# Feed-forward bias folded into the gate and expert weights by shifting the second layer norm by one

A Trainium2 kernel in raw Bass, reviewed for correctness before it was run.

## The reference

~~~python
import numpy as np
import jax
import jax.numpy as jnp
def _softmax(x, axis=-1):
    return jax.nn.softmax(x, axis=axis)
def _gelu(x):
    return jax.nn.gelu(x, approximate=True)
def _silu(x):
    return jax.nn.silu(x)
def _sigmoid(x):
    return jax.nn.sigmoid(x)
def _layernorm(x, axis=-1, eps=1e-05):
    m = jnp.mean(x, axis=axis, keepdims=True)
    v = jnp.var(x, axis=axis, keepdims=True)
    return (x - m) / jnp.sqrt(v + eps)
def _scatter_add(tgt, idx, src, axis=0):
    return tgt.at[idx].add(src)
def _segment_sum(src, seg, n):
    return jax.ops.segment_sum(src, seg, n)
kernel_name = 'mk_lm_tower_d1_tok_ids1024_r4_67f6c7'
def setup_inputs(seed: int=0):
    np.random.seed(seed)
    _w = jnp.asarray
    def _rec_inputs():
        import jax
        import jax.numpy as jnp
        _rk = jax.random.key(seed)
        x = jax.random.randint(jax.random.fold_in(_rk, 1), (64, 128), 0, 12564, jnp.int32)
        return x
    x = _rec_inputs()
    def _L0_tok_setup():
        import jax, jax.numpy as jnp
        import numpy as np
        VOCAB, DIM, N_DOM, EXP = (50257, 256, 8, 32)
        B, S = (4, 1024)
        key = jax.random.key(seed)
        k1, k2, k3, k4, k5, k6 = jax.random.split(key, 6)
        token_ids = jax.random.randint(k1, (B, S), 0, VOCAB, dtype=jnp.int32)
        dom = jax.random.randint(k2, (VOCAB,), 0, N_DOM, dtype=jnp.int32)
        routed = jax.random.uniform(k3, (VOCAB,)) < 0.2
        domain_map = jnp.where(routed, dom, jnp.int32(-1))
        emb_table = jax.random.normal(k4, (VOCAB, DIM), dtype=jnp.float32) * 0.02
        lim_e = 0.1 * np.sqrt(6.0 / (DIM + EXP))
        lim_p = 0.1 * np.sqrt(6.0 / (EXP + DIM))
        W_exp = jax.random.uniform(k5, (N_DOM, EXP, DIM), minval=-lim_e, maxval=lim_e, dtype=jnp.float32)
        W_proj = jax.random.uniform(k6, (N_DOM, DIM, EXP), minval=-lim_p, maxval=lim_p, dtype=jnp.float32)
        return {'token_ids': token_ids, 'domain_map': domain_map, 'emb_table': emb_table, 'W_exp': W_exp, 'W_proj': W_proj}
    _L0_tok_all = _L0_tok_setup()
    _L0_tok_in = {k: v for k, v in _L0_tok_all.items() if k in ('domain_map', 'emb_table', 'W_exp', 'W_proj')}
    del _L0_tok_all
    def _L0_attn_setup():
        import jax, jax.numpy as jnp
        import numpy as np
        import math
        D_MODEL = 256
        N_HEADS = 16
        D_HEAD = D_MODEL // N_HEADS
        WINDOW_LEN = 128
        DILATION = 4
        SEQ = 768
        BATCH = 1
        def _causal_windowed_bias(seq_len):
            idx = jnp.arange(seq_len)
            diff = idx[:, None] - idx[None, :]
            allowed = (diff >= 0) & (diff // DILATION < WINDOW_LEN) & (diff % DILATION == 0)
            return jnp.where(allowed, 0.0, -jnp.inf).astype(jnp.float32)
        key = jax.random.key(seed)
        ks = jax.random.split(key, 10)
        def xavier(k, shape):
            fan_out, fan_in = shape
            lim = math.sqrt(6.0 / (fan_in + fan_out))
            return jax.random.uniform(k, shape, jnp.float32, -lim, lim)
        return {'x': jax.random.normal(ks[0], (SEQ, BATCH, D_MODEL), jnp.float32), 'beta': 0.1 * jax.random.normal(ks[1], (N_HEADS,), jnp.float32), 'Wq': xavier(ks[2], (D_MODEL, D_MODEL)), 'bq': jnp.zeros((D_MODEL,), jnp.float32), 'Wk': xavier(ks[3], (D_MODEL, D_MODEL)), 'bk': jnp.zeros((D_MODEL,), jnp.float32), 'Wv': xavier(ks[4], (D_MODEL, D_MODEL)), 'bv': jnp.zeros((D_MODEL,), jnp.float32), 'Wo': xavier(ks[5], (D_MODEL, D_MODEL)), 'bo': jnp.zeros((D_MODEL,), jnp.float32)}
    _L0_attn_all = _L0_attn_setup()
    _L0_attn_in = {k: v for k, v in _L0_attn_all.items() if k in ('beta', 'Wq', 'bq', 'Wk', 'bk', 'Wv', 'bv', 'Wo', 'bo')}
    del _L0_attn_all
    def _L0_ffn_setup():
        import jax, jax.numpy as jnp
        import numpy as np
        B, S, H, E = (8, 1024, 256, 8)
        key = jax.random.key(seed)
        k1, k2, k3 = jax.random.split(key, 3)
        x = jax.random.normal(k1, (B, S, H), dtype=jnp.float32)
        Wg = jax.random.normal(k2, (H, E), dtype=jnp.float32) * (1.0 / np.sqrt(H))
        bg = jnp.zeros((E,), dtype=jnp.float32)
        We = jax.random.normal(k3, (H, H), dtype=jnp.float32) * (1.0 / np.sqrt(H))
        be = jnp.zeros((H,), dtype=jnp.float32)
        return {'x': x, 'Wg': Wg, 'bg': bg, 'We': We, 'be': be}
    _L0_ffn_all = _L0_ffn_setup()
    _L0_ffn_in = {k: v for k, v in _L0_ffn_all.items() if k in ('Wg', 'bg', 'We', 'be')}
    del _L0_ffn_all
    return {'x': x, 'L0_tok_domain_map': _L0_tok_in['domain_map'], 'L0_tok_emb_table': _L0_tok_in['emb_table'], 'L0_tok_W_exp': _L0_tok_in['W_exp'], 'L0_tok_W_proj': _L0_tok_in['W_proj'], 'L0_attn_beta': _L0_attn_in['beta'], 'L0_attn_Wq': _L0_attn_in['Wq'], 'L0_attn_bq': _L0_attn_in['bq'], 'L0_attn_Wk': _L0_attn_in['Wk'], 'L0_attn_bk': _L0_attn_in['bk'], 'L0_attn_Wv': _L0_attn_in['Wv'], 'L0_attn_bv': _L0_attn_in['bv'], 'L0_attn_Wo': _L0_attn_in['Wo'], 'L0_attn_bo': _L0_attn_in['bo'], 'L0_ffn_Wg': _L0_ffn_in['Wg'], 'L0_ffn_bg': _L0_ffn_in['bg'], 'L0_ffn_We': _L0_ffn_in['We'], 'L0_ffn_be': _L0_ffn_in['be']}
def reference(x, L0_tok_domain_map, L0_tok_emb_table, L0_tok_W_exp, L0_tok_W_proj, L0_attn_beta, L0_attn_Wq, L0_attn_bq, L0_attn_Wk, L0_attn_bk, L0_attn_Wv, L0_attn_bv, L0_attn_Wo, L0_attn_bo, L0_ffn_Wg, L0_ffn_bg, L0_ffn_We, L0_ffn_be):
    import jax
    import jax.numpy as jnp
    def _L0_tok_ref(token_ids, domain_map, emb_table, W_exp, W_proj):
        import jax, jax.numpy as jnp
        import numpy as np
        VOCAB, DIM, N_DOM, EXP = (50257, 256, 8, 32)
        B, S = (4, 1024)
        base = emb_table[token_ids]
        dom = domain_map[token_ids]
        out = base
        n_domains = W_exp.shape[0]
        for d in range(n_domains):
            mask = (dom == d)[..., None].astype(base.dtype)
            expanded = jnp.einsum('bsd,ed->bse', base, W_exp[d])
            corr = jnp.einsum('bse,de->bsd', expanded, W_proj[d])
            out = out + 0.1 * corr * mask
        return out
    def _L0_attn_ref(x, beta, Wq, bq, Wk, bk, Wv, bv, Wo, bo):
        import jax, jax.numpy as jnp
        import numpy as np
        import math
        D_MODEL = 256
        N_HEADS = 16
        D_HEAD = D_MODEL // N_HEADS
        WINDOW_LEN = 128
        DILATION = 4
        SEQ = 768
        BATCH = 1
        def _causal_windowed_bias(seq_len):
            idx = jnp.arange(seq_len)
            diff = idx[:, None] - idx[None, :]
            allowed = (diff >= 0) & (diff // DILATION < WINDOW_LEN) & (diff % DILATION == 0)
            return jnp.where(allowed, 0.0, -jnp.inf).astype(jnp.float32)
        s, b, d = x.shape
        def split_heads(t):
            return t.reshape(s, b, N_HEADS, D_HEAD).transpose(1, 2, 0, 3)
        q = split_heads(x @ Wq.T + bq)
        k = split_heads(x @ Wk.T + bk)
        v = split_heads(x @ Wv.T + bv)
        q = q / (math.sqrt(D_HEAD) * jnp.exp(beta)[None, :, None, None])
        bias = _causal_windowed_bias(s)
        scores = jnp.einsum('bhsd,bhtd->bhst', q, k) + bias
        attn = jax.nn.softmax(scores, axis=-1)
        ctx = jnp.einsum('bhst,bhtd->bhsd', attn, v)
        ctx = ctx.transpose(2, 0, 1, 3).reshape(s, b, d)
        return ctx @ Wo.T + bo
    def _L0_ffn_ref(x, Wg, bg, We, be):
        import jax, jax.numpy as jnp
        import numpy as np
        B, S, H, E = (8, 1024, 256, 8)
        b, s, h = x.shape
        tokens = x.reshape(-1, h)
        logits = tokens @ Wg + bg
        probs = jax.nn.softmax(logits, axis=1)
        best = jnp.argmax(logits, axis=1)
        best_p = jnp.take_along_axis(probs, best[:, None], axis=1)[:, 0]
        expert_out = tokens @ We + be
        out = expert_out * best_p[:, None]
        return out.reshape(b, s, h)
    h = _L0_tok_ref(x, L0_tok_domain_map, L0_tok_emb_table, L0_tok_W_exp, L0_tok_W_proj)
    h = h + _L0_attn_ref(_layernorm(h, axis=-1), L0_attn_beta, L0_attn_Wq, L0_attn_bq, L0_attn_Wk, L0_attn_bk, L0_attn_Wv, L0_attn_bv, L0_attn_Wo, L0_attn_bo)
    h = h + _L0_ffn_ref(_layernorm(h, axis=-1), L0_ffn_Wg, L0_ffn_bg, L0_ffn_We, L0_ffn_be)
    return h
_drawn_inputs = setup_inputs
def setup_inputs(seed=0):
    import zlib
    import numpy as np
    out = dict(_drawn_inputs(seed))
    spreads = {'L0_attn_bq': (0.0, 0.1),
     'L0_attn_bk': (0.0, 0.8),
     'L0_attn_bv': (0.0, 0.1),
     'L0_attn_bo': (0.0, 0.1),
     'L0_ffn_bg': (0.0, 0.369),
     'L0_ffn_be': (0.0, 0.1)}
    factors = {'L0_tok_W_exp': 8.0, 'L0_tok_W_proj': 8.0}
    for name, (base, spread) in spreads.items():
        noise = np.random.default_rng([zlib.crc32(name.encode()), seed]).standard_normal(out[name].shape)
        drawn = base * np.exp(spread * noise) if base else spread * noise
        out[name] = jnp.asarray(drawn.astype(out[name].dtype))
    for name, factor in factors.items():
        out[name] = (out[name] * factor).astype(out[name].dtype)
    return out
~~~

## The kernel before

This version passed the check below.

Parts that the change does not touch are left out, as marked.

~~~python
import concourse.bass as bass
from concourse import mybir
from contextlib import ExitStack
FP32 = mybir.dt.float32
BF16 = mybir.dt.bfloat16
FP32R = mybir.dt.float32r
INT32 = mybir.dt.int32
ALU = mybir.AluOpType
ACT = mybir.ActivationFunctionType
AX = mybir.AxisListType
SEQ, BATCH = 64, 128
DIM = 256
VOCAB = 50257
N_DOM, EXPAND = 8, 32
HEADS, D_HEAD = 16, 16
DILATION = 4
N_EXP = 8
LN_EPS = 1e-5
TOKENS = SEQ * BATCH
TILE = 128
CHUNK = 2 * TILE
N_CHUNK = TOKENS // CHUNK
BLOCK = 32
BLOCKS = TILE // BLOCK
HALVES = DIM // 128
QUAD_HEADS = HEADS // 4
C_IDENT, C_MASK, C_SLOT, C_DOMAIN, C_END = 0, 128, 160, 164, 166
# ... lines 28 to 33 left out
IDS_LAG, LAST_LAG = -2, 5
LOOP_FROM, LOOP_TO = 10, 30
def run_steps(engine, step):
# ... lines 37 to 43 left out
    for n in range(LOOP_TO, N_CHUNK + LAST_LAG):
        peeled(n)
def is_first(c):
    return isinstance(c.k, int) and c.k == 0
def wait_past(engine, sem, count):
    if not isinstance(count, int) or count > 0:
        engine.wait_ge(sem, count)
def at_most_all(count, per_chunk=1):
    return min(count, per_chunk * N_CHUNK) if isinstance(count, int) else count
def build_lm_tower(nc, ids, domain_map, emb_table, w_exp, w_proj, wq, wk, wv, wo, bo, wg, bg, we, be,
                   columns, consts, out):
    ctx = ExitStack()
    with ctx:
        def sb(name, shape, dt=FP32):
            return ctx.enter_context(nc.sbuf_tensor(name, shape, dt))
        def sem(name):
            return ctx.enter_context(nc.semaphore(name))
        const_sb = sb("const_sb", [128, C_END])
        ident = const_sb[:, C_IDENT:C_IDENT + 128]
        causal = const_sb[:, C_MASK:C_MASK + BLOCK]
        slot_mask = const_sb[:, C_SLOT:C_SLOT + 4]
        row_domain = const_sb[:, C_DOMAIN:C_DOMAIN + 2]
        ident_bf = sb("ident_bf", [128, 128], BF16)
        ones_bf = sb("ones_bf", [128, 128], BF16)
        w_exp_sb = sb("w_exp_sb", [128, HALVES, DIM])
        w_proj_sb = sb("w_proj_sb", [128, HALVES, DIM])
        wq_sb = sb("wq_sb", [128, HALVES, DIM])
        wk_sb = sb("wk_sb", [128, HALVES, DIM])
        wv_sb = sb("wv_sb", [128, HALVES, DIM])
        wo_sb = sb("wo_sb", [128, HALVES, DIM])
        wf_sb = sb("wf_sb", [128, HALVES, DIM + N_EXP])
        columns_sb = sb("columns_sb", [128, 4, HALVES])
        bq_sb, bk_sb, bv_sb, beta_sb = (columns_sb[:, n, :] for n in range(4))
        q_scale = sb("q_scale", [128, HALVES])
        q_bias = sb("q_bias", [128, HALVES])
        N_BIAS = 2 * DIM + N_EXP
        parts_of = {name: [sb(f"{name}_{part}", [128, HALVES, width], FP32R) for part in ("hi", "lo")]
                    for name, width in (("w_exp", DIM), ("w_proj", DIM), ("wq", DIM), ("wk", DIM), ("wv", DIM), ("wo", DIM), ("wf", DIM + N_EXP))}
        bias_row = sb("bias_row", [1, N_BIAS])
        bias_rest = sb("bias_rest", [1, N_BIAS])
        bias_rest2 = sb("bias_rest2", [1, N_BIAS])
        bo_sb = sb("bo_sb", [128, DIM])
        bias_parts = sb("bias_parts", [128, N_BIAS], BF16)
        minus_half = sb("minus_half", [128, 2])
        minus_one = sb("minus_one", [128, 2])
        eps = sb("eps", [128, 2])
        def pair(name, shape, dt=FP32):
            return [sb(f"{name}{p}", shape, dt) for p in range(2)]
        id_sb = pair("id_sb", [128, 2], INT32)
        dom_int = pair("dom_int", [128, 2], INT32)
        dom_bf = pair("dom_bf", [128, 2], BF16)
        def four(name, shape, dt=FP32):
            return [sb(f"{name}{p}", shape, dt) for p in range(4)]
        base = pair("base", [128, 2, DIM])
        base_hi = pair("base_hi", [128, HALVES, CHUNK], FP32R)
        base_lo = pair("base_lo", [128, HALVES, CHUNK], FP32R)
        dom_row = pair("dom_row", [128, CHUNK])
        expert_t = pair("expert_t", [128, HALVES, CHUNK])
# ... lines 102 to 114 left out
        probs = pair("probs", [128, 16, BLOCK])
        probs_t = [[sb(f"probs_t{p}{t}", [128, 16, BLOCK]) for t in range(2)] for p in range(2)]
        score_max = pair("score_max", [128, 16])
        prob_inv = pair("prob_inv", [128, 2, HEADS])
# ... lines 119 to 122 left out
        xn2 = pair("xn2", [128, 2, DIM])
        xn2_hi = pair("xn2_hi", [128, HALVES, CHUNK], FP32R)
        xn2_lo = pair("xn2_lo", [128, HALVES, CHUNK], FP32R)
        out_sb = pair("out_sb", [128, 2, DIM])
        gate_max = pair("gate_max", [128, 2])
        gate_shift = pair("gate_shift", [128, 2, N_EXP])
        gate_exp = pair("gate_exp", [128, 2, N_EXP])
        gate_sum = pair("gate_sum", [128, 2])
        gate_best = pair("gate_best", [128, 2])
        ln = []
        for w in (1, 2):
            ln.append(dict(
                raw=pair(f"ln{w}_raw", [128, 2, 6]), stat=pair(f"ln{w}_stat", [128, 2, 2]),
                var=pair(f"ln{w}_var", [128, 2]), rstd=pair(f"ln{w}_rstd", [128, 2]),
                mr=pair(f"ln{w}_mr", [128, 2]), shift=pair(f"ln{w}_shift", [128, 2])))
        ps = ctx.enter_context(nc.psum_tensor("ps", [128, 8, 512], FP32))
        def halves(bank):
            return ps[:, bank, :].rearrange("p (a n) -> p a n", a=2)
        ps_ctx = ps[:, 0:2, 0:HEADS * (D_HEAD + 1)].rearrange("p t (m e) -> p t m e", m=HEADS)
        ps_bo, ps_wo_bv = ps[:, 0, 0:DIM], ps[0:1, 1, 0:DIM]
        ps_ctx_t, ps_xn2_t = halves(0), halves(1)
        ps_base_t, ps_attn = halves(2), halves(2)
        ps_k = halves(3)
        ps_scores = [ps[:, bank, :].rearrange("p (m t) -> p m t", t=BLOCK) for bank in (3, 2)]
        ps_ffn = ps[:, 4:6, 0:DIM + N_EXP]
        ps_dom, ps_expert = ps[:, 4, 0:CHUNK], halves(5)
        ps_v = halves(6)
        ps_q, ps_xn1_t, ps_tok = halves(7), halves(7), halves(7)
        s_consts, s_wexp, s_wproj, s_qkvw, s_wof, s_rows, s_columns = (
            sem(n) for n in ("consts_in", "wexp_in", "wproj_in", "qkv_weights_in", "wo_wffn_in", "bias_rows_in",
                             "columns_in"))
        s_passed = sem("passed")
        s_setup_v, s_setup_g, s_setup_a, s_setup_p = (sem(n) for n in ("setup_vector", "setup_pool", "setup_act",
                                                                       "setup_pe"))
        v_diag_cleared, weights_hi, weights_lo = (sem(n) for n in ("v_diag_cleared", "weights_hi", "weights_lo"))
# ... lines 158 to 160 left out
        base_turned, dom_spread, expert_done, tok_done, xn1_turned = (
            sem(n) for n in ("base_turned", "dom_spread", "expert_done", "tok_done", "xn1_turned"))
        q_done, k_done, v_done, ctx_done, ctx_turned, attn_done, xn2_turned, ffn_done = (
            sem(n) for n in ("q_done", "k_done", "v_done", "ctx_done", "ctx_turned", "attn_done", "xn2_turned",
                             "ffn_done"))
        scores_done, scores_masked, max_done, scores_shifted, exp_done, probs_turned = (
                [sem(f"{n}{t}") for t in range(2)]
# ... lines 168 to 192 left out
        def _(sp):
# ... lines 194 to 205 left out
            for w, dst in ((wq, wq_sb), (wk, wk_sb), (wv, wv_sb)):
                sp.dma_start(dst[:, :, :], w.rearrange("(a p) m -> p a m", p=128)).then_inc(s_qkvw, 16)
            sp.dma_start(wo_sb[:, :, :], wo.rearrange("(a p) m -> p a m", p=128)).then_inc(s_wof, 16)
            sp.dma_start(wf_sb[:, :, 0:DIM], we.rearrange("(a p) m -> p a m", p=128)).then_inc(s_wof, 16)
            sp.dma_start(wf_sb[:, :, DIM:], wg.rearrange("(a p) m -> p a m", p=128)).then_inc(s_wof, 16)
            for b, at, n in ((bo, 0, DIM), (be, DIM, DIM), (bg, 2 * DIM, N_EXP)):
                sp.dma_start(bias_row[0:1, at:at + n], b.rearrange("(a n) -> a n", a=1)).then_inc(s_rows, 16)
            def step(chunk_of):
                if (c := chunk_of(IDS_LAG)) is not None:
# ... lines 215 to 223 left out
        def _(pool):
# ... lines 225 to 242 left out
            def layernorm_scalars(w, c):
                L, p = ln[w], c.par
                pool.wait_ge(ln_stat[w], c.k + 1)
                wait_past(pool, xn1_saved if w == 0 else xn2_saved, c.k - 1)
                pool.tensor_tensor(L["var"][p][:, :], L["stat"][p][:, :, 1], eps[:, :], ALU.add)\
                    .then_inc(ln_var[w], 1)
                pool.wait_ge(ln_var[w], c.k + 1)
                pool.tensor_tensor(L["rstd"][p][:, :], L["var"][p][:, :], minus_half[:, :], ALU.pow)\
                    .then_inc(ln_rstd[w], 1)
                pool.wait_ge(ln_rstd[w], c.k + 1)
                pool.tensor_tensor(L["mr"][p][:, :], L["stat"][p][:, :, 0], L["rstd"][p][:, :], ALU.mult)\
                    .then_inc(ln_mr[w], 1)
                pool.wait_ge(ln_mr[w], c.k + 1)
                pool.tensor_tensor(L["shift"][p][:, :], L["mr"][p][:, :], minus_one[:, :], ALU.mult)\
                    .then_inc(ln_shift[w], 1)
            def save_expert_lo(c):
                pool.wait_ge(expert_hi_saved, c.k + 1)
                wait_past(pool, tok_done, c.k - 1)
                pool.tensor_tensor(expert_lo[c.par][:, :, :], expert_t[c.par][:, :, :],
                                   expert_hi[c.par][:, :, :].bitcast(FP32), ALU.subtract)\
                    .then_inc(expert_lo_saved, 1)
            def add_output_bias(c):
                pool.wait_ge(h1_saved, c.k + 1)
                if is_first(c):
                    pool.wait_ge(s_setup_a, 2)
                wait_past(pool, h2_saved, c.k - 3)
                pool.tensor_tensor(h1_bo[c.quad][:, :, :], h1[c.quad][:, :, :],
                                   bo_sb[:, :].unsqueeze(1).to_broadcast([128, 2, DIM]), ALU.add)\
                    .then_inc(h1_bo_saved, 1)
            def shift_scores(c, t):
                pool.wait_ge(max_done[t], c.k + 1)
                wait_past(pool, exp_done[t], c.k)
                pool.tensor_tensor(shifted[t][:, :, :], scores[t][:, :, :],
                                   score_max[t][:, :].unsqueeze(2).to_broadcast([128, 16, BLOCK]),
                                   ALU.subtract).then_inc(scores_shifted[t], 1)
            for tile, value in ((minus_half, -0.5), (minus_one, -1.0), (eps, LN_EPS)):
                pool.memset(tile[:, :], value).then_inc(s_setup_g, 1)
            pool.wait_ge(s_setup_g, 3)
            def step(chunk_of):
                if (c := chunk_of(4)) is not None:
                    shift_scores(c, 0)
                if (c := chunk_of(1)) is not None:
                    cast_domains(c)
                if (c := chunk_of(4)) is not None:
                    add_output_bias(c)
                    shift_scores(c, 1)
                if (c := chunk_of(2)) is not None:
                    layernorm_scalars(0, c)
                if (c := chunk_of(0)) is not None:
                    gather(c)
# ... lines 293 to 298 left out
        def _(act):
            act.wait_ge(s_columns, 16)
            act.activation(q_scale[:, :], beta_sb[:, :], ACT.Exp, scale=-1.0).then_inc(s_setup_a, 1)
            def round_weights(names, sbs, arrived, count):
                act.wait_ge(arrived, count)
                for name, w_sb in zip(names, sbs):
                    act.activation(parts_of[name][0][:, :, :], w_sb[:, :, :], ACT.Copy).then_inc(weights_hi, 1)
            round_weights(("w_exp",), (w_exp_sb,), s_wexp, 16)
            round_weights(("w_proj",), (w_proj_sb,), s_wproj, 16)
            def save_domains(c):
                act.wait_ge(dom_spread, c.k + 1)
                wait_past(act, expert_masked, c.k - 1)
                act.activation(dom_row[c.par][:, :], ps_dom, ACT.Copy).then_inc(dom_saved, 1)
            def normalise(w, c, src, dst, saved, turned):
                L, p = ln[w], c.par
                act.wait_ge(ln_shift[w], c.k + 1)
                wait_past(act, turned, c.k - 1)
                for t in range(2):
                    last = act.activation(dst[p][:, t, :], src[:, t, :], ACT.Identity,
                                          scale=L["rstd"][p][:, t:t + 1], bias=L["shift"][p][:, t:t + 1])
                last.then_inc(saved, 1)
            def save_hi(c, psum, hi, produced, saved, used):
# ... lines 321 to 328 left out
            def save_output_bias():
                act.wait_ge(s_setup_p, 2)
                act.activation(bo_sb[:, :], ps_bo, ACT.Copy).then_inc(s_setup_a, 1)
            def gate_exponentials(c):
                act.wait_ge(gate_shifted, c.k + 1)
# ... lines 334 to 343 left out
            def save_q(c):
                act.wait_ge(q_done, c.k + 1)
                if is_first(c):
                    act.wait_ge(s_setup_v, 3)
                for t in range(2):
                    wait_past(act, scores_done[t], c.k - 1)
# ... lines 350 to 368 left out
            def step(chunk_of):
# ... lines 370 to 377 left out
                if (c := chunk_of(0)) is not None:
                    save_domains(c)
                    if is_first(c):
                        round_weights(("wq", "wk", "wv"), (wq_sb, wk_sb, wv_sb), s_qkvw, 16 * 3)
                if (c := chunk_of(5)) is not None:
                    save_hi(c, ps_xn2_t, xn2_hi, xn2_turned, xn2_hi_saved, ffn_done)
                if (c := chunk_of(3)) is not None:
                    exponentials(c, 0)
# ... lines 386 to 388 left out
                if (c := chunk_of(1)) is not None:
                    normalise(0, c, h1[c.quad], xn1, xn1_saved, xn1_turned)
                if (c := chunk_of(0)) is not None:
                    save_expert_hi(c)
                if (c := chunk_of(1)) is not None:
                    save_hi(c, ps_xn1_t, xn1_hi, xn1_turned, xn1_hi_saved, v_done)
                if (c := chunk_of(2)) is not None:
                    save_v_diagonal(c)
                if (c := chunk_of(5)) is not None:
                    gate_exponentials(c)
                if (c := chunk_of(1)) is not None:
                    if is_first(c):
                        round_weights(("wo", "wf"), (wo_sb, wf_sb), s_wof, 16 * 3)
                        save_output_bias()
            run_steps(act, step)
        @block.vector
        def _(dve):
            dve.wait_ge(s_consts, 16)
            dve.tensor_copy(ident_bf[:, :], ident)
            dve.memset(ones_bf[:, :], 1.0)
            dve.memset(bias_parts[:, :], 0.0).then_inc(s_setup_v, 1)
            dve.wait_ge(s_setup_a, 1)
            dve.tensor_scalar(q_scale[:, :], q_scale[:, :], float(D_HEAD) ** -0.5, None, ALU.mult)\
               .then_inc(s_setup_v, 1)
            dve.wait_ge(s_setup_v, 2)
            dve.tensor_tensor(q_bias[:, :], bq_sb[:, :], q_scale[:, :], ALU.mult).then_inc(s_setup_v, 1)
            def split_biases():
                dve.wait_ge(s_setup_p, 1)
                dve.wait_ge(s_rows, 16 * 3)
                dve.tensor_tensor(bias_row[0:1, 0:DIM], ps_wo_bv, bias_row[0:1, 0:DIM], ALU.add)\
                   .then_inc(s_setup_v, 1)
                dve.wait_ge(s_setup_v, 4)
                dve.tensor_copy(bias_parts[0:1, :], bias_row[0:1, :]).then_inc(s_setup_v, 1)
                dve.wait_ge(s_setup_v, 5)
                dve.tensor_tensor(bias_rest[0:1, :], bias_row[0:1, :], bias_parts[0:1, :], ALU.subtract)\
                   .then_inc(s_setup_v, 1)
                dve.wait_ge(s_setup_v, 6)
                dve.tensor_copy(bias_parts[32:33, :], bias_rest[0:1, :])
                dve.tensor_copy(bias_row[0:1, :].bitcast(BF16)[:, 0:N_BIAS], bias_rest[0:1, :])\
                   .then_inc(s_setup_v, 1)
                dve.wait_ge(s_setup_v, 7)
                dve.tensor_tensor(bias_rest2[0:1, :], bias_rest[0:1, :],
                                  bias_row[0:1, :].bitcast(BF16)[:, 0:N_BIAS], ALU.subtract)\
                   .then_inc(s_setup_v, 1)
                dve.wait_ge(s_setup_v, 8)
                dve.tensor_copy(bias_parts[64:65, :], bias_rest2[0:1, :]).then_inc(s_setup_v, 1)
            def split_weights(names, sbs, done_before):
                for n, (name, w_sb) in enumerate(zip(names, sbs)):
                    hi, lo = parts_of[name]
                    dve.wait_ge(weights_hi, done_before + n + 1)
                    dve.tensor_tensor(lo[:, :, :], w_sb[:, :, :], hi[:, :, :].bitcast(FP32), ALU.subtract)\
                       .then_inc(weights_lo, 1)
            def clear_v_diagonal(p):
                dve.memset(v_diag[p][:, :, :, :, :, :], 0.0).then_inc(v_diag_cleared, 1)
                dve.wait_ge(v_diag_cleared, 2 * p + 1)
                for u in range(4):
                    last = dve.memset(v_diag[p][32 * u:32 * u + 32, :, :, u, D_HEAD, :], 1.0)
                last.then_inc(v_diag_cleared, 1)
            clear_v_diagonal(0)
            split_weights(("w_exp",), (w_exp_sb,), 0)
            def save_lo(c, psum, hi, lo, hi_saved, saved, used):
                dve.wait_ge(hi_saved, c.k + 1)
                wait_past(dve, used, c.k - 1)
                dve.tensor_tensor(lo[c.par][:, :, :], psum, hi[c.par][:, :, :].bitcast(FP32), ALU.subtract)\
                   .then_inc(saved, 1)
            def statistics(w, c, src):
                L, p = ln[w], c.par
                dve.wait_ge(h1_saved if w == 0 else h2_saved, c.k + 1)
                wait_past(dve, ln_shift[w], c.k - 1)
                for t in range(2):
                    last = dve.bn_stats(L["raw"][p][:, t, :], src[:, t, :])
# ... lines 460 to 465 left out
            def mask_experts(c):
# ... lines 467 to 469 left out
                for a in range(HALVES):
                    last = dve.scalar_tensor_tensor(expert_t[c.par][:, a, :], dom_row[c.par][:, :],
                                                    row_domain[:, a:a + 1], ps_expert[:, a, :],
                                                    ALU.is_equal, ALU.mult)
                last.then_inc(expert_masked, 1)
            def first_residual(c):
# ... lines 476 to 479 left out
                dve.scalar_tensor_tensor(h1[c.quad][:, :, :], ps_tok, 0.1, base[c.par][:, :, :],
                                         ALU.mult, ALU.add).then_inc(h1_saved, 1)
            def second_residual(c):
                dve.wait_ge(attn_done, c.k + 1)
# ... lines 484 to 510 left out
            def divide_context(c):
# ... lines 512 to 515 left out
                dve.tensor_tensor(context[c.par][:, :, :, :], ps_ctx[:, :, :, 0:D_HEAD],
                                  prob_inv[c.par][:, :, :].unsqueeze(3).to_broadcast([128, 2, HEADS, D_HEAD]),
                                  ALU.mult).then_inc(ctx_saved, 1)
            def shift_gate(c):
                dve.wait_ge(ffn_done, c.k + 1)
                wait_past(dve, gate_exp_done, c.k - 1)
                dve.tensor_reduce(gate_max[c.par][:, :], ps_ffn[:, :, DIM:], AX.X, ALU.max)\
                   .then_inc(gate_max_done, 1)
                dve.wait_ge(gate_max_done, c.k + 1)
                dve.tensor_tensor(gate_shift[c.par][:, :, :], ps_ffn[:, :, DIM:],
                                  gate_max[c.par][:, :].unsqueeze(2).to_broadcast([128, 2, N_EXP]),
                                  ALU.subtract).then_inc(gate_shifted, 1)
            def best_probability(c):
                dve.wait_ge(gate_exp_done, c.k + 1)
# ... lines 530 to 534 left out
            def final_residual(c):
                dve.wait_ge(gate_ready, c.k + 1)
                wait_past(dve, out_stored[c.par], 16 * c.pair)
                for t in range(2):
                    dve.scalar_tensor_tensor(out_sb[c.par][:, t, :], ps_ffn[:, t, 0:DIM],
                                             gate_best[c.par][:, t:t + 1], h2[c.quad][:, t, :],
                                             ALU.mult, ALU.add).then_inc(out_saved, 1)
            def step(chunk_of):
                if (c := chunk_of(0)) is not None:
# ... lines 544 to 550 left out
                if (c := chunk_of(5)) is not None:
                    save_lo(c, ps_xn2_t, xn2_hi, xn2_lo, xn2_hi_saved, xn2_lo_saved, ffn_done)
                if (c := chunk_of(3)) is not None:
                    turn_probs(c, 1)
                if (c := chunk_of(0)) is not None:
                    if is_first(c):
                        split_weights(("w_proj",), (w_proj_sb,), 1)
                    mask_experts(c)
                    if is_first(c):
                        split_weights(("wq", "wk", "wv"), (wq_sb, wk_sb, wv_sb), 2)
                        split_biases()
                if (c := chunk_of(4)) is not None:
# ... lines 563 to 576 left out
                    divide_context(c)
                if (c := chunk_of(2)) is not None:
                    mask_scores(c, 1)
                    take_max(c, 1)
                if (c := chunk_of(5)) is not None:
                    final_residual(c)
                if (c := chunk_of(0)) is not None:
                    first_residual(c)
                    statistics(0, c, h1[c.quad])
                if (c := chunk_of(1)) is not None:
                    if is_first(c):
                        clear_v_diagonal(1)
                if (c := chunk_of(2)) is not None:
                    if is_first(c):
                        split_weights(("wo", "wf"), (wo_sb, wf_sb), 5)
            run_steps(dve, step)
        @block.tensor
        def _(pe):
            def turn(src, dst, sem_done):
                for a in range(HALVES):
                    for t in range(2):
                        last = pe.transpose(dst[:, a, t * TILE:(t + 1) * TILE],
                                            src[:, t, a * 128:(a + 1) * 128], ident)
                last.then_inc(sem_done, 1)
            def features_out(dst, weight, src_hi, src_lo, sem_done):
                w_hi, w_lo = weight
                passes = ((w_hi, src_hi), (w_hi, src_lo), (w_lo, src_hi))
                for m in range(HALVES):
                    for a in range(HALVES):
                        for n, (w, src) in enumerate(passes):
                            last = pe.matmul(dst[:, m, :], w[:, a, m * 128:(m + 1) * 128], src[:, a, :],
                                             start=(a == 0 and n == 0), stop=(a == HALVES - 1 and n == 2))
                last.then_inc(sem_done, 1)
            def tokens_out(dst, weight, src_hi, src_lo, sem_done, bias=None):
                w_hi, w_lo = weight
                passes = ((src_hi, w_hi), (src_hi, w_lo), (src_lo, w_hi))
                for t in range(2):
                    for a in range(HALVES):
                        for n, (src, w) in enumerate(passes):
                            last = pe.matmul(dst[:, t, :], src[:, a, t * TILE:(t + 1) * TILE], w[:, a, :],
                                             start=(a == 0 and n == 0),
                                             stop=(a == HALVES - 1 and n == 2 and bias is None))
                    if bias is not None:
                        last = pe.matmul(dst[:, t, :], ones_bf[:, :], bias, start=False, stop=True)
                last.then_inc(sem_done, 1)
            def turn_base(c):
                if is_first(c):
                    pe.wait_ge(s_consts, 16)
                pe.wait_ge(base_in[c.par], 32 * c.pair + 32)
                wait_past(pe, base_lo_saved, c.k)
                wait_past(pe, scores_masked[1], c.k - 2)
                wait_past(pe, h2_saved, c.k - 4)
                turn(base[c.par], ps_base_t, base_turned)
            def spread_domains(c):
                if is_first(c):
                    pe.wait_ge(s_setup_v, 1)
                pe.wait_ge(dom_cast, c.k + 1)
                wait_past(pe, dom_saved, c.k)
                wait_past(pe, out_saved, 2 * c.k - 10)
                for t in range(2):
                    last = pe.matmul(ps_dom[:, t * TILE:(t + 1) * TILE],
                                     dom_bf[c.par][:, t:t + 1].to_broadcast([128, 128]), ident_bf[:, :],
                                     start=True, stop=True)
                last.then_inc(dom_spread, 1)
            def expert_product(c):
                if is_first(c):
                    pe.wait_ge(weights_lo, 1)
                pe.wait_ge(base_lo_saved, c.k + 1)
                wait_past(pe, expert_masked, c.k)
                wait_past(pe, out_saved, 2 * c.k - 10)
                features_out(ps_expert, parts_of["w_exp"], base_hi[c.par], base_lo[c.par], expert_done)
            def token_projection(c):
                if is_first(c):
                    pe.wait_ge(weights_lo, 2)
                pe.wait_ge(expert_lo_saved, c.k + 1)
                wait_past(pe, h1_saved, c.k)
                wait_past(pe, q_saved, c.k - 1)
                wait_past(pe, xn1_lo_saved, c.k)
                tokens_out(ps_tok, parts_of["w_proj"], expert_hi[c.par], expert_lo[c.par], tok_done)
            def turn_xn1(c):
                pe.wait_ge(xn1_saved, c.k + 1)
# ... lines 658 to 661 left out
            def k_product(c):
                if is_first(c):
                    pe.wait_ge(weights_lo, 5)
                pe.wait_ge(xn1_lo_saved, c.k + 1)
                wait_past(pe, k_saved, c.k)
                wait_past(pe, scores_masked[0], c.k)
                features_out(ps_k, parts_of["wk"], xn1_hi[c.par], xn1_lo[c.par], k_done)
            def q_product(c):
                pe.wait_ge(xn1_lo_saved, c.k + 1)
                wait_past(pe, q_saved, c.k)
                pe.wait_ge(h1_saved, at_most_all(c.k + 2))
                features_out(ps_q, parts_of["wq"], xn1_hi[c.par], xn1_lo[c.par], q_done)
            def v_product(c):
                pe.wait_ge(xn1_lo_saved, c.k + 1)
                wait_past(pe, v_saved, c.k)
                tokens_out(ps_v, parts_of["wv"], xn1_hi[c.par], xn1_lo[c.par], v_done)
            def score_product(c, t):
                pe.wait_ge(q_saved, c.k + 1)
                pe.wait_ge(k_spread, c.k + 1)
                wait_past(pe, scores_masked[t], c.k)
                if t == 0:
                    pe.wait_ge(k_saved, c.k + 1)
                else:
                    pe.wait_ge(base_lo_saved, at_most_all(c.k + 3))
                    wait_past(pe, h2_saved, c.k - 1)
                stand_alone(pe, c)
                for b in range(BLOCKS):
                    cols = slice(t * TILE + b * BLOCK, t * TILE + (b + 1) * BLOCK)
                    for u in range(4):
                        rows = slice(64 * (u % 2), 64 * (u % 2) + 64)
                        last = pe.matmul(ps_scores[t][32 * u:32 * u + 32, 4 * b:4 * b + 4, :],
                                         q_t[c.par][rows, u // 2, cols],
                                         k_slots[c.par][rows, u // 2, :, cols], start=True, stop=True)
                last.then_inc(scores_done[t], 1)
            def context_product(c):
                if is_first(c):
                    pe.wait_ge(s_setup_a, 2)
                pe.wait_ge(v_saved, c.k + 1)
                for t in range(2):
                    pe.wait_ge(probs_turned[t], c.k + 1)
                wait_past(pe, ctx_saved, c.k)
                wait_past(pe, ctx_lo_saved, c.k)
                wait_past(pe, xn2_lo_saved, c.k - 1)
                for t in range(2):
                    for i in range(4):
                        for b in range(BLOCKS):
                            last = pe.matmul(ps_ctx[32 * b:32 * b + 32, t, 4 * i:4 * i + 4, :],
                                             probs_t[c.par][t][:, 4 * b + i, :],
                                             v_diag[c.par][:, t, b, :, :, i], start=True, stop=True)
                last.then_inc(ctx_done, 1)
            def turn_context(c):
# ... lines 713 to 715 left out
            def output_product(c):
                if is_first(c):
                    pe.wait_ge(weights_lo, 6)
                pe.wait_ge(ctx_lo_saved, c.k + 1)
                wait_past(pe, h2_saved, c.k)
                pe.wait_ge(scores_masked[1], at_most_all(c.k + 2))
                pe.wait_ge(base_lo_saved, at_most_all(c.k + 5))
                tokens_out(ps_attn, parts_of["wo"], ctx_hi[c.par], ctx_lo[c.par], attn_done)
            def turn_xn2(c):
                pe.wait_ge(xn2_saved, c.k + 1)
                wait_past(pe, xn2_lo_saved, c.k)
                pe.wait_ge(ctx_saved, at_most_all(c.k + 2))
                turn(xn2[c.par], ps_xn2_t, xn2_turned)
            def feed_forward(c):
                if is_first(c):
                    pe.wait_ge(weights_lo, 7)
                pe.wait_ge(xn2_lo_saved, c.k + 1)
                wait_past(pe, out_saved, 2 * c.k)
                pe.wait_ge(dom_saved, at_most_all(c.k + 6))
                pe.wait_ge(expert_masked, at_most_all(c.k + 6))
                tokens_out(ps_ffn, parts_of["wf"], xn2_hi[c.par], xn2_lo[c.par], ffn_done,
                           bias_parts[:, DIM:])
            def add_up_v_bias():
                pe.wait_ge(s_columns, 16)
                pe.wait_ge(s_wof, 16 * 3)
                for a in range(HALVES):
                    last = pe.matmul(ps_wo_bv, bv_sb[:, a:a + 1], wo_sb[:, a, :],
                                     start=(a == 0), stop=(a == HALVES - 1))
                last.then_inc(s_setup_p, 1)
            def spread_output_bias():
                pe.wait_ge(s_setup_v, 9)
                pe.matmul(ps_bo, ones_bf[:, :], bias_parts[:, 0:DIM], start=True, stop=True)\
                  .then_inc(s_setup_p, 1)
            def step(chunk_of):
                if (c := chunk_of(2)) is not None:
                    k_product(c)
                if (c := chunk_of(1)) is not None:
                    token_projection(c)
                if (c := chunk_of(4)) is not None:
                    turn_context(c)
                if (c := chunk_of(5)) is not None:
                    turn_xn2(c)
                if (c := chunk_of(0)) is not None:
                    turn_base(c)
# ... lines 760 to 772 left out
                    turn_xn1(c)
                if (c := chunk_of(5)) is not None:
                    feed_forward(c)
                if (c := chunk_of(3)) is not None:
                    context_product(c)
                if (c := chunk_of(2)) is not None:
                    score_product(c, 1)
                if (c := chunk_of(0)) is not None:
                    if is_first(c):
                        add_up_v_bias()
                if (c := chunk_of(1)) is not None:
                    if is_first(c):
                        spread_output_bias()
            run_steps(pe, step)
def lay_out_constants():
    import numpy as np
    c = np.zeros((128, C_END), np.float32)
    p = np.arange(128)
    c[:, C_IDENT:C_IDENT + 128] = np.eye(128)
    query, key = (p % BLOCK)[:, None], np.arange(BLOCK)[None, :]
    seen = (query // 16 == key // 16) & (key <= query)
    c[:, C_MASK:C_MASK + BLOCK] = np.where(seen, 0.0, -1e30)
    c[:, C_SLOT:C_SLOT + 4] = (p // D_HEAD % 4)[:, None] == np.arange(4)[None, :]
    c[:, C_DOMAIN:C_DOMAIN + 2] = (p[:, None] + 128 * np.arange(2)[None, :]) // EXPAND
    return c
def kernel(**inputs):
# ... lines 799 to 807 left out
    arrays = {
# ... lines 809 to 812 left out
        "w_proj": a["L0_tok_W_proj"].transpose(0, 2, 1).reshape(DIM, DIM),
        "wq": a["L0_attn_Wq"].T, "wk": a["L0_attn_Wk"].T, "wv": wv_in_quad_order, "wo": in_ctx_order,
        "columns": np.stack([x.reshape(HALVES, 128).T for x in per_feature], 1),
        "bo": a["L0_attn_bo"],
# ... lines 817 to 819 left out
    arrays = {k: np.ascontiguousarray(v) for k, v in arrays.items()}
    nc = bacc.Bacc("TRN2", target_bir_lowering=False, num_devices=1)
    args = {k: nc.dram_tensor(k, v.shape, mybir.dt.from_np(v.dtype), kind="ExternalInput").ap()
            for k, v in arrays.items()}
    out = nc.dram_tensor("out", (TOKENS, DIM), FP32, kind="ExternalOutput").ap()
# ... lines 825 to 829 left out
~~~

## The change

The change removes the bias matmul from every feed-forward product. The second layer norm now yields `xn + 1`, whose features add up to 256 for every token, so a constant added to each weight row acts as a bias. At setup the tensor engine takes minus the column sums of `wf`. The vector engine adds the biases, the result is spread over all partitions, and 1/256 of it is added to `wf_sb` before the weights are split into high and low parts.

~~~diff
--- before.py
+++ after.py
@@ -85,8 +85,9 @@
         bo_sb = sb("bo_sb", [128, DIM])
         bias_parts = sb("bias_parts", [128, N_BIAS], BF16)
         minus_half = sb("minus_half", [128, 2])
         minus_one = sb("minus_one", [128, 2])
+        one = sb("one", [128, 2])
         eps = sb("eps", [128, 2])
         def pair(name, shape, dt=FP32):
             return [sb(f"{name}{p}", shape, dt) for p in range(2)]
         id_sb = pair("id_sb", [128, 2], INT32)
@@ -138,9 +139,10 @@
         ps = ctx.enter_context(nc.psum_tensor("ps", [128, 8, 512], FP32))
         def halves(bank):
             return ps[:, bank, :].rearrange("p (a n) -> p a n", a=2)
         ps_ctx = ps[:, 0:2, 0:HEADS * (D_HEAD + 1)].rearrange("p t (m e) -> p t m e", m=HEADS)
-        ps_bo, ps_wo_bv = ps[:, 0, 0:DIM], ps[0:1, 1, 0:DIM]
+        ps_w_sum, ps_wo_bv = ps[0:1, 0, 0:DIM + N_EXP], ps[0:1, 1, 0:DIM]
+        ps_bo, ps_bf = ps[:, 0, 0:DIM], ps[:, 1, 0:DIM + N_EXP]
         ps_ctx_t, ps_xn2_t = halves(0), halves(1)
         ps_base_t, ps_attn = halves(2), halves(2)
         ps_k = halves(3)
         ps_scores = [ps[:, bank, :].rearrange("p (m t) -> p m t", t=BLOCK) for bank in (3, 2)]
@@ -252,10 +254,14 @@
                 pool.wait_ge(ln_rstd[w], c.k + 1)
                 pool.tensor_tensor(L["mr"][p][:, :], L["stat"][p][:, :, 0], L["rstd"][p][:, :], ALU.mult)\
                     .then_inc(ln_mr[w], 1)
                 pool.wait_ge(ln_mr[w], c.k + 1)
-                pool.tensor_tensor(L["shift"][p][:, :], L["mr"][p][:, :], minus_one[:, :], ALU.mult)\
-                    .then_inc(ln_shift[w], 1)
+                if w == 0:
+                    pool.tensor_tensor(L["shift"][p][:, :], L["mr"][p][:, :], minus_one[:, :], ALU.mult)\
+                        .then_inc(ln_shift[w], 1)
+                else:
+                    pool.tensor_tensor(L["shift"][p][:, :], one[:, :], L["mr"][p][:, :], ALU.subtract)\
+                        .then_inc(ln_shift[w], 1)
             def save_expert_lo(c):
                 pool.wait_ge(expert_hi_saved, c.k + 1)
                 wait_past(pool, tok_done, c.k - 1)
                 pool.tensor_tensor(expert_lo[c.par][:, :, :], expert_t[c.par][:, :, :],
@@ -274,11 +280,11 @@
                 wait_past(pool, exp_done[t], c.k)
                 pool.tensor_tensor(shifted[t][:, :, :], scores[t][:, :, :],
                                    score_max[t][:, :].unsqueeze(2).to_broadcast([128, 16, BLOCK]),
                                    ALU.subtract).then_inc(scores_shifted[t], 1)
-            for tile, value in ((minus_half, -0.5), (minus_one, -1.0), (eps, LN_EPS)):
+            for tile, value in ((minus_half, -0.5), (minus_one, -1.0), (one, 1.0), (eps, LN_EPS)):
                 pool.memset(tile[:, :], value).then_inc(s_setup_g, 1)
-            pool.wait_ge(s_setup_g, 3)
+            pool.wait_ge(s_setup_g, 4)
             def step(chunk_of):
                 if (c := chunk_of(4)) is not None:
                     shift_scores(c, 0)
                 if (c := chunk_of(1)) is not None:
@@ -397,10 +403,13 @@
                 if (c := chunk_of(5)) is not None:
                     gate_exponentials(c)
                 if (c := chunk_of(1)) is not None:
                     if is_first(c):
-                        round_weights(("wo", "wf"), (wo_sb, wf_sb), s_wof, 16 * 3)
+                        round_weights(("wo",), (wo_sb,), s_wof, 16 * 3)
                         save_output_bias()
+                if (c := chunk_of(2)) is not None:
+                    if is_first(c):
+                        round_weights(("wf",), (wf_sb,), s_setup_v, 10)
             run_steps(act, step)
         @block.vector
         def _(dve):
             dve.wait_ge(s_consts, 16)
@@ -414,9 +423,10 @@
             dve.tensor_tensor(q_bias[:, :], bq_sb[:, :], q_scale[:, :], ALU.mult).then_inc(s_setup_v, 1)
             def split_biases():
                 dve.wait_ge(s_setup_p, 1)
                 dve.wait_ge(s_rows, 16 * 3)
-                dve.tensor_tensor(bias_row[0:1, 0:DIM], ps_wo_bv, bias_row[0:1, 0:DIM], ALU.add)\
+                dve.tensor_tensor(bias_row[0:1, 0:DIM], ps_wo_bv, bias_row[0:1, 0:DIM], ALU.add)
+                dve.tensor_tensor(bias_row[0:1, DIM:], ps_w_sum, bias_row[0:1, DIM:], ALU.add)\
                    .then_inc(s_setup_v, 1)
                 dve.wait_ge(s_setup_v, 4)
                 dve.tensor_copy(bias_parts[0:1, :], bias_row[0:1, :]).then_inc(s_setup_v, 1)
                 dve.wait_ge(s_setup_v, 5)
@@ -431,8 +441,14 @@
                                   bias_row[0:1, :].bitcast(BF16)[:, 0:N_BIAS], ALU.subtract)\
                    .then_inc(s_setup_v, 1)
                 dve.wait_ge(s_setup_v, 8)
                 dve.tensor_copy(bias_parts[64:65, :], bias_rest2[0:1, :]).then_inc(s_setup_v, 1)
+            def fold_feed_forward_bias():
+                dve.wait_ge(s_setup_p, 2)
+                for a in range(HALVES):
+                    last = dve.scalar_tensor_tensor(wf_sb[:, a, :], ps_bf, 1.0 / DIM, wf_sb[:, a, :],
+                                                    ALU.mult, ALU.add)
+                last.then_inc(s_setup_v, 1)
             def split_weights(names, sbs, done_before):
                 for n, (name, w_sb) in enumerate(zip(names, sbs)):
                     hi, lo = parts_of[name]
                     dve.wait_ge(weights_hi, done_before + n + 1)
@@ -585,11 +601,15 @@
                     statistics(0, c, h1[c.quad])
                 if (c := chunk_of(1)) is not None:
                     if is_first(c):
                         clear_v_diagonal(1)
-                if (c := chunk_of(2)) is not None:
-                    if is_first(c):
-                        split_weights(("wo", "wf"), (wo_sb, wf_sb), 5)
+                        fold_feed_forward_bias()
+                if (c := chunk_of(2)) is not None:
+                    if is_first(c):
+                        split_weights(("wo",), (wo_sb,), 5)
+                if (c := chunk_of(3)) is not None:
+                    if is_first(c):
+                        split_weights(("wf",), (wf_sb,), 6)
             run_steps(dve, step)
         @block.tensor
         def _(pe):
             def turn(src, dst, sem_done):
@@ -606,19 +626,17 @@
                         for n, (w, src) in enumerate(passes):
                             last = pe.matmul(dst[:, m, :], w[:, a, m * 128:(m + 1) * 128], src[:, a, :],
                                              start=(a == 0 and n == 0), stop=(a == HALVES - 1 and n == 2))
                 last.then_inc(sem_done, 1)
-            def tokens_out(dst, weight, src_hi, src_lo, sem_done, bias=None):
+            def tokens_out(dst, weight, src_hi, src_lo, sem_done):
                 w_hi, w_lo = weight
                 passes = ((src_hi, w_hi), (src_hi, w_lo), (src_lo, w_hi))
                 for t in range(2):
                     for a in range(HALVES):
                         for n, (src, w) in enumerate(passes):
                             last = pe.matmul(dst[:, t, :], src[:, a, t * TILE:(t + 1) * TILE], w[:, a, :],
                                              start=(a == 0 and n == 0),
-                                             stop=(a == HALVES - 1 and n == 2 and bias is None))
-                    if bias is not None:
-                        last = pe.matmul(dst[:, t, :], ones_bf[:, :], bias, start=False, stop=True)
+                                             stop=(a == HALVES - 1 and n == 2))
                 last.then_inc(sem_done, 1)
             def turn_base(c):
                 if is_first(c):
                     pe.wait_ge(s_consts, 16)
@@ -695,8 +713,9 @@
                 last.then_inc(scores_done[t], 1)
             def context_product(c):
                 if is_first(c):
                     pe.wait_ge(s_setup_a, 2)
+                    pe.wait_ge(s_setup_v, 10)
                 pe.wait_ge(v_saved, c.k + 1)
                 for t in range(2):
                     pe.wait_ge(probs_turned[t], c.k + 1)
                 wait_past(pe, ctx_saved, c.k)
@@ -732,20 +751,24 @@
                 pe.wait_ge(xn2_lo_saved, c.k + 1)
                 wait_past(pe, out_saved, 2 * c.k)
                 pe.wait_ge(dom_saved, at_most_all(c.k + 6))
                 pe.wait_ge(expert_masked, at_most_all(c.k + 6))
-                tokens_out(ps_ffn, parts_of["wf"], xn2_hi[c.par], xn2_lo[c.par], ffn_done,
-                           bias_parts[:, DIM:])
+                tokens_out(ps_ffn, parts_of["wf"], xn2_hi[c.par], xn2_lo[c.par], ffn_done)
             def add_up_v_bias():
+                pe.wait_ge(s_setup_g, 2)
                 pe.wait_ge(s_columns, 16)
                 pe.wait_ge(s_wof, 16 * 3)
                 for a in range(HALVES):
-                    last = pe.matmul(ps_wo_bv, bv_sb[:, a:a + 1], wo_sb[:, a, :],
+                    pe.matmul(ps_wo_bv, bv_sb[:, a:a + 1], wo_sb[:, a, :],
+                              start=(a == 0), stop=(a == HALVES - 1))
+                for a in range(HALVES):
+                    last = pe.matmul(ps_w_sum, minus_one[:, 0:1], wf_sb[:, a, :],
                                      start=(a == 0), stop=(a == HALVES - 1))
                 last.then_inc(s_setup_p, 1)
-            def spread_output_bias():
+            def spread_biases():
                 pe.wait_ge(s_setup_v, 9)
-                pe.matmul(ps_bo, ones_bf[:, :], bias_parts[:, 0:DIM], start=True, stop=True)\
+                pe.matmul(ps_bo, ones_bf[:, :], bias_parts[:, 0:DIM], start=True, stop=True)
+                pe.matmul(ps_bf, ones_bf[:, :], bias_parts[:, DIM:], start=True, stop=True)\
                   .then_inc(s_setup_p, 1)
             def step(chunk_of):
                 if (c := chunk_of(2)) is not None:
                     k_product(c)
@@ -781,9 +804,9 @@
                     if is_first(c):
                         add_up_v_bias()
                 if (c := chunk_of(1)) is not None:
                     if is_first(c):
-                        spread_output_bias()
+                        spread_biases()
             run_steps(pe, step)
 def lay_out_constants():
     import numpy as np
     c = np.zeros((128, C_END), np.float32)
~~~

## The check

The check is the build for the chip, then a run in the instruction-level simulator with its race detector on. The run must end, and the outputs must be finite and agree with the reference within bounds. The ways it can end:

A. it passes
B. a data race: two accesses to the same memory (SBUF, PSUM or DRAM) that nothing orders, a PSUM bank conflict among them
C. a semaphore race: a wait that different increments can meet, or an increment or clear that is not ordered with a wait and can change what the wait sees
D. deadlock or hang: instructions wait on each other for ever, whether the build finds the cycle, the simulator stops, or the run times out
E. NaN or inf turns up in an output or on the way
F. wrong values: finite, but they differ from the reference by more than the check allows
G. a read of memory that was never written or still holds another tile's data, or an access out of bounds
H. the build refuses the kernel: no space, an operand or instruction that the hardware rules do not allow, or a check of the builder such as low-precision accumulation
I. the chip stops the program with an error

## The review, before the run

**Algebra.** With x' = xn + 1 and sum(x') = 256, x'·(W + (b − colsum W)/256) = xn·W + b. `ps_w_sum` is `minus_one` times `wf_sb`, which is −colsum. `bias_row[0:1, DIM:]` holds be then bg, matching the column order We, Wg in `wf_sb`. The Pool code computes `one - mr` only for `w != 0`, so the first norm is unchanged. `xn2` feeds only `turn_xn2`; the residual uses `h2`.

**Numerics.** Three bf16 parts carry about 24 bits of b − colsum. A constant error e in the shift now costs e·sum(W') = e·b. The entries of x' are slightly larger, but the three-pass product still loses only about 2^-24 relative. This is safe.

**`s_setup_v`.**
- Three setup increments come first. In `split_biases` the first add lost its increment and the second add carries it, giving 4.
- The chain then runs 5 to 9 as before, and the fold gives 10.
- The add without an increment precedes the counted one on the same in-order engine, the pattern already used for `bias_parts[32:33, :]`.

**`s_setup_p` and `s_setup_g`.**
- `s_setup_p` is 1 after the column sums and 2 after the `ps_bf` matmul. Both still sit on the last matmul of their group.
- Four memsets match `pool.wait_ge(s_setup_g, 4)`. `minus_one` is the second, so the tensor engine's wait for 2 covers it. Only Pool increments this semaphore.

**PSUM banks 0 and 1.**
- `ps_w_sum` (bank 0) and `ps_wo_bv` (bank 1) are read before `s_setup_v` reaches 4. `spread_biases` overwrites both banks only after 9.
- ACT then reads `ps_bo` in bank 0 and DVE reads `ps_bf` in bank 1, both after `s_setup_p` 2.
- The next writer is `context_product(0)`, which waits for `s_setup_a` 2 and the new `s_setup_v` 10. The other users, `turn_context` and `turn_xn2`, come later on the same engine.
- Every group opens with `start=True`, and 264 fp32 columns fit a bank.

**`wf_sb`.**
- The DMAs are covered by `s_wof` 48 on the tensor engine, whose reads end before `s_setup_p` 1.
- The in-place fold waits for `s_setup_p` 2.
- ACT rounds `wf` after `s_setup_v` 10, and DVE subtracts after `weights_hi` 7.
- No access is left unordered. Input and output of the fold are the same access pattern, with one PSUM input.

**Weight counts.** ACT order is w_exp, w_proj, three qkv, wo, wf, so `weights_hi` runs 1 to 7. DVE splits with `done_before` 5 for wo and 6 for wf. The waits `weights_lo` 6 and 7 in `output_product` and `feed_forward` still name the right tensors.

**Deadlock, the place that deserves the least trust.**
- DVE folds at the end of trip 1. Just before, `first_residual(1)` needs the token projection that the tensor engine runs in its trip 2, after `spread_biases`. `s_setup_p` 2 is therefore already met.
- ACT waits for 10 at the end of trip 2. Its `normalise` for chunk 1 in that trip already depends on `statistics` for chunk 1, which sits immediately before the fold in DVE order. Only `clear_v_diagonal(1)` lies between.
- DVE's wf split ends trip 3, where `turn_probs` already needs ACT's trip 3 exponentials.
- `context_product(0)` is trip 3 and `feed_forward(0)` is trip 5, both later than what they wait for. There is no cycle.

**Build.** One [128, 2] tile adds 8 bytes per partition. The fp32 [128, 1] stationary operand mirrors `bv_sb[:, a:a+1]`. All vector operands that the change adds start at partition 0. `tokens_out` now closes each group on its last pass, and no caller still passes a bias.

The remaining risk is in the unseen lines, chiefly a hidden dependency in the first trips.

A 0.91, B 0.02, C 0.01, D 0.02, E 0.005, F 0.02, G 0.005, H 0.01, I 0.00.

Forecast: A

## The result

The version passed the check.

## Which parts matter

Each of these was run through the same check:

- the change without its part at lines 256 to 280 (from `pool.tensor_tensor(L["shift"][p][:, :], L["mr"][p][:, :], minus_one[:,`) of the kernel before: gave wrong values ("output 0 (64, 128, 256): relative error 9.235e-02 (under 2e-2 is asked for); farthest at (2, 97, 22): 3.3592073917388916 for 4.120733261108398")

## Why

**The two halves of the rewrite meet.** The Pool code makes the second norm's shift `one[:, :]` minus `mr`, so the features of a token are xn + 1 and add up to 256. `ps_w_sum` holds minus the column sums of `wf_sb`, `split_biases` adds be and bg, and the fold adds 1/256 of the result to every weight row. The product is then xn·W + b.

The run without lines 256 to 280 decides this point. There the weights are folded but the shift stays at minus `mr`. The features of a token add up to nearly zero, so the folded constant cancels and both biases vanish. The output was off by a relative 9.235e-02. The farthest element, 3.359 for 4.121, is probably the lost gate bias moving the best probability, since be has a spread of only 0.1. The check can therefore see the loss of the two biases together.

**`wf_sb`, rewritten in place.** Four steps follow one another:
- The tensor engine reads it raw for the column sums, behind `s_wof` 48, and ends with `s_setup_p` 1.
- The fold waits with `dve.wait_ge(s_setup_p, 2)` and raises `s_setup_v` to 10.
- ACT rounds it in `round_weights(("wf",), (wf_sb,), s_setup_v, 10)`.
- The vector engine subtracts after `weights_hi` 7.

Had ACT kept the old wait on `s_wof`, no wait of the rounding itself would name the fold. `normalise` in that trip depends on `statistics` for chunk 1, which precedes the fold in vector order. `save_expert_hi` for chunk 2, earlier in the same trip, needs the result of `mask_experts` for chunk 2, which follows the fold in vector order, so it probably gives the order indirectly; its wait is in the lines left out. In the old place, at the end of trip 1, nothing printed would hold the rounding behind the fold, and that would be a data race (not run).

**Code order against deadlock.** With lag k giving chunk n − k at trip n, the vector engine folds at the end of trip 1. ACT waits for 10 at the end of trip 2, and the vector engine waits for `weights_hi` 7 at the end of trip 3. If the vector engine's split of wf stood before its fold, it would wait for ACT's seventh rounding, while ACT waited for the fold behind it. Neither would move (not run).

**Counts.** The second bias add takes over the increment of the first, so 4 now covers both on one in-order engine. The chain ends at 9 and the fold makes 10. An increment on both adds would let `dve.wait_ge(s_setup_v, 4)` pass after the first and shift every later count (not run). On Pool, `minus_one` is the second memset, which is what `pe.wait_ge(s_setup_g, 2)` needs.

**Banks 0 and 1.** The one-row sums are read before `s_setup_v` 4, and `spread_biases` overwrites both banks only after 9. ACT then reads bank 0 and the vector engine reads bank 1. `context_product` waits for `s_setup_a` 2 and `s_setup_v` 10 before it reuses them.

**Not settled.** No run leaves out a single wait. The new wait for 10 in `context_product` may be spare: it also waits for `probs_turned`, and `turn_probs` comes after the fold in vector order. The exact loss of precision was not measured; the pass shows only that it stays within the bound.

## On a chip

The pass leaves the fp32r rounding and the fp32 setup matmuls on the real array open; nothing shown compares the two. The bank order carries over: the PSUM page of the Trainium skill says that two engines on one bank and quadrant at once raise an error, and the code's semaphores keep the setup users of banks 0 and 1 apart.

## The review in hindsight

The forecast of A was right. Two steps decided it: the identity x'·(W + (b − colsum W)/256) = xn·W + b, checked against the column order of `wf_sb` and `bias_row`, and the trip count that puts the fold before ACT's wait for 10 and that wait before the split of wf. The run with the old shift confirms the first step, since the folded weights give wrong values without the added one.

One statement went further than its support: that the three-pass product "loses only about 2^-24 relative". Nothing printed says how many bits the FP32R parts keep, so that number was assumed. The conclusion did not hang on it, because the check asks for 2e-2.

The review also listed the new `s_setup_v` 10 wait in `context_product` as part of the order on banks 0 and 1 without noting that `probs_turned` probably gives that order already. This does not change the verdict.

## What to carry to other kernels

When a bias is folded into weights through a constant added to the features, check the producer of the features and the rewritten weights as one change: with only the weights changed here, the bias vanished and the output was off by 9.2e-02. When a weight buffer is rewritten in place at setup, list its raw readers, the rewrite and its later readers, and find the semaphore value between each two. Then put the waits in code order on every engine to see that none stands before the increment it depends on.
